# Stack of graph attention and graph aggregation layers over a batch

A Trainium2 kernel in raw Bass, and a series of changes to it. Each change is traced through the code, then its result is given.

Each graph passes through stages A to F and a final store, and `SKEW` sets how many iterations after A each stage runs, so several graphs are in flight at once. `run_iterations` gives every engine the same sequence: a number of peeled iterations, a `Fori` loop of two iterations per trip, and a drain of `DEPTH` iterations. PE does the matmuls and transposes in four rotating `mid_bank` PSUM banks plus two attention and two value banks. ACT, DVE and Pool copy and transform the results, and SP issues the loads, the row broadcasts and the stores. Semaphores that count graphs order the iterations: `done` and `dma_done` compute the count to wait for, and `mid` makes PE wait until the previous owner of a bank has been read.

## The inputs

The reference program's inputs, by name, type and shape:

~~~text
x: float32 [32, 256, 128]
adj: float32 [32, 256, 256]
L0_gnn_fc_w: float32 [128, 1024]
L0_gnn_fc_b: float32 [1024]
L0_gnn_q_w: float32 [128, 1]
L0_gnn_q_b: float32 [1]
L0_gnn_k_w: float32 [128, 1]
L0_gnn_k_b: float32 [1]
L0_gnn_fp_w: float32 [1024, 128]
L0_gnn_fp_b: float32 [128]
L1_gnn_eps: float32 [1]
L1_gnn_W1: float32 [128, 256]
L1_gnn_b1: float32 [256]
L1_gnn_W2: float32 [256, 128]
L1_gnn_b2: float32 [128]
L2_gnn_epsilon: float32 []
L2_gnn_W1: float32 [128, 512]
L2_gnn_b1: float32 [512]
L2_gnn_rms_weight: float32 [512]
L2_gnn_W2: float32 [512, 128]
L2_gnn_b2: float32 [128]
L3_gnn_W: float32 [128, 128]
L3_gnn_a: float32 [4, 64]
~~~

## The kernel

This version passes the check below. Parts that the changes do not touch are left out, as marked.

~~~python
from contextlib import ExitStack
import concourse.bass as bass
from concourse import mybir
ALU = mybir.AluOpType
ACT = mybir.ActivationFunctionType
AX = mybir.AxisListType
F32 = mybir.dt.float32
F16 = mybir.dt.float16
BF16 = mybir.dt.bfloat16
P = 128
H0, H3 = 8, 4
A0, A3 = 0.01, 0.2
D3 = P // H3
HID1, HID2 = 256, 512
LN_EPS, RMS_EPS = 1e-5, 1e-6
CLAMP = 60.0
BIG = 2.0 ** 127
FLOOR = 2.0 ** -80
GV = P + 1
GROUPS = ((0, 3), (3, 6), (6, 8))
UNITS = [(g, nb) for g in range(3) for nb in range(2)]
NO = 2
SKEW = dict(A=0, B=1, P=2, C=3, D=4, E=5, F=6, S=7)
DEPTH = max(SKEW.values())
RING = 8
PHASES = [
    ("A_xT", "A"), ("A_adjT", "A"), ("E_xT", "E"), ("D_agg", "D"), ("E_rows", "E"),
    ("D_h0", "D"), ("F_V", "F"), ("D_h1", "D"), ("A_rows", "A"), ("F_O0", "F"),
    ("E_E", "E"), ("F_O1", "F"), ("C_agg", "C"), ("A_E", "A"), ("F_T", "F"),
    ("D_t0", "D"), ("C_h", "C"), ("D_t1", "D"), ("D_y", "D"), ("C_y", "C"),
]
NMID = 4
ACT0 = (True, True, True, True)
ACT3 = (True, True)
KROW = 32
INDEX = {name: k for k, (name, _) in enumerate(PHASES)}
class Signals:
    def __init__(self, new):
        def each(name, n):
            return [new(f"{name}{k}") for k in range(n)]
        self.weights_loaded = new("weights_loaded")
        self.ident_zero, self.ident_ready = new("ident_zero"), new("ident_ready")
        self.turned, self.turned_read, self.folded = new("turned"), new("turned_read"), new("folded")
        self.zeroed, self.ablk_ready, self.b21_split = new("zeroed"), new("ablk_ready"), new("b21_split")
        self.qk_summed, self.constants_ready = new("qk_summed"), new("constants_ready")
        self.x_loaded, self.adj_loaded = new("x_loaded"), new("adj_loaded")
        self.xT_done, self.xT_ready = new("xT_done"), new("xT_ready")
# ... lines 48 to 51 left out
        self.R_stored, self.R_loaded = new("R_stored"), new("R_loaded")
        self.E_done, self.E_ready = new("E_done"), new("E_ready")
        self.val_done, self.val_ready = each("val_done", 4), each("val_ready", 4)
        self.edge_done, self.weight_ready = each("edge_done", 4), each("weight_ready", 4)
        self.xbias_ready = new("xbias_ready")
        self.attn_done, self.attn_sum, self.attn_read = each("attn_done", 6), each("attn_sum", 6), each("attn_read", 6)
        self.tree1_done, self.tree2_done, self.tree3_done = new("tree1_done"), new("tree2_done"), new("tree3_done")
        self.zsum_ready, self.sg0_ready = new("zsum_ready"), new("sg0_ready")
# ... lines 60 to 74 left out
        self.R3_stored, self.R3_loaded = new("R3_stored"), new("R3_loaded")
        self.E3_done, self.E3_ready = new("E3_done"), new("E3_ready")
        self.V3_done, self.V3_ready = new("V3_done"), new("V3_ready")
        self.edge3_done, self.weight3_ready = each("edge3_done", 2), each("weight3_ready", 2)
        self.out3T_done, self.out3T_ready = each("out3T_done", 2), each("out3T_ready", 2)
        self.out3_done, self.sum3_done, self.out3_read = new("out3_done"), new("sum3_done"), new("out3_read")
        self.out_stored = new("out_stored")
        self.ln = {s: NormSignals(new, s) for s in "TCDF"}
    def freed(self):
        return {"A_xT": self.xT_ready, "A_adjT": self.adjT_ready, "A_rows": self.rows_read, "A_E": self.E_ready,
                "C_agg": self.agg1_ready, "C_h": self.hid1_ready, "C_y": self.ln["C"].y,
                "D_agg": self.agg2_ready, "D_h0": self.sumsq_done[0], "D_h1": self.sumsq_done[1],
                "D_t0": self.silT_ready[0], "D_t1": self.silT_ready[1], "D_y": self.ln["D"].y,
                "E_xT": self.x3T_ready, "E_rows": self.rows3_read, "E_E": self.E3_ready,
                "F_V": self.V3_ready, "F_O0": self.out3T_ready[0], "F_O1": self.out3T_ready[1],
                "F_T": self.out3_read}
class NormSignals:
    def __init__(self, new, s):
        self.y, self.stats, self.mv = new(f"y_{s}"), new(f"stats_{s}"), new(f"mv_{s}")
        self.ve, self.rstd, self.norm = new(f"ve_{s}"), new(f"rstd_{s}"), new(f"norm_{s}")
class Iteration:
    def __init__(self, eng, graphs, number=None, loop=None):
        self.eng, self.graphs, self.number = eng, graphs, number
        self.base, self.kept = loop, {}
    def second(self):
        it = Iteration(self.eng, self.graphs)
        it.base, it.kept, it.shift = self.base, self.kept, 1
        return it
    shift = 0
    def plus(self, c):
        if self.number is not None:
            return self.number + c
        c += self.shift
        if c not in self.kept:
            self.kept[c] = self.eng.snap(self.base + c)
            self.eng.compute_val(self.kept[c])
        return self.kept[c]
    def plus16(self, c):
        if self.number is not None:
            return 16 * (self.number + c)
        c += self.shift
        if ("16", c) not in self.kept:
            self.kept["16", c] = self.eng.snap(self.base * 16 + 16 * c)
            self.eng.compute_val(self.kept["16", c])
        return self.kept["16", c]
    def active(self, stage, back=0):
        return self.number is None or 0 <= self.number - back - SKEW[stage] < self.graphs
    def parity(self, stage):
        i = self.number if self.number is not None else self.shift
        return (i - SKEW[stage]) % 2
    def graph(self, stage):
        return self.plus(-SKEW[stage])
    def slot(self, stage):
        c = -SKEW[stage]
        if self.number is not None:
            return (self.number + c) % RING
        c += self.shift
        if ("slot", c) not in self.kept:
            self.kept["slot", c] = self.eng.snap((self.base + c) % RING)
            self.eng.compute_val(self.kept["slot", c])
        return self.kept["slot", c]
    def had(self, stage, ago):
        return self.number is None or self.number - SKEW[stage] - ago >= 0
    def done(self, stage, ago=0):
        return self.plus(1 - SKEW[stage] - ago)
    def dma_done(self, stage, ago=0):
        return self.plus16(1 - SKEW[stage] - ago)
def run_iterations(eng, graphs, body, dma_waits=()):
    first = SKEW["F"] + 2
    for i in range(first):
        body(Iteration(eng, graphs, number=i))
    with eng.Fori(first // 2, graphs // 2) as pair:
        it = Iteration(eng, graphs, loop=pair * 2)
        for c in range(-DEPTH - 1, 3):
            it.plus(c)
        for stage, ago in dma_waits:
            for c in range(2):
                it.plus16(1 - SKEW[stage] - ago + c)
        body(it)
        body(it.second())
    for i in range(graphs, graphs + DEPTH):
        body(Iteration(eng, graphs, number=i))
def gnn_stack(nc, x, adj, fc_w, fc_b, q_w, q_b, k_w, k_b, fp_w, fp_b,
              eps1, w11, b11, w12, b12, eps2, w21, b21, rms_w, w22, b22, w3, a3, out):
    B, N, D = x.shape
    NB = N // P
    assert D == P and NB == 2 and B % 2 == 0
    with ExitStack() as ctx:
        def sb(name, shape, dt=F32):
            return ctx.enter_context(nc.sbuf_tensor(name, shape, dt))
        def two(name, shape, dt=F32):
            return [sb(f"{name}_{p}", shape, dt) for p in range(2)]
        def bank(name):
            return ctx.enter_context(nc.psum_tensor(name, [P, 512], F32))
        attn_bank = [bank(f"attn_bank{k}") for k in range(NO)]
        val_bank = [bank(f"val_bank{k}") for k in range(2)]
        mid_bank = [bank(f"mid_bank{k}") for k in range(NMID)]
# ... lines 172 to 186 left out
        RMSW = sb("RMSW", [P, HID2])
# ... lines 188 to 201 left out
        E = two("E", [P, NB, 2, H0])
        nE = two("nE", [P, NB, H0])
        R = two("R", [P, H0, N])
        G = two("G", [P, NB, H0, GV])
# ... lines 206 to 209 left out
        T = two("T", [P, NB, H0, P])
# ... lines 211 to 250 left out
        R_dram = nc.dram_tensor("R_dram", [2, H0, N], F32, kind="Internal").ap()
        R3_dram = nc.dram_tensor("R3_dram", [2, H3, N], F32, kind="Internal").ap()
# ... lines 253 to 266 left out
        sig = Signals(lambda name: ctx.enter_context(nc.semaphore(name)))
        freed = sig.freed()
        ln = sig.ln
        LOADS = 21
        with nc.Block() as block:
            @block.sync
            def _(sp):
                def load(dst, src):
                    sp.dma_start(dst, src).then_inc(sig.weights_loaded, 16)
                load(fcw[:, :], fc_w)
                load(fpw[:, :, :], fp_w.rearrange("(h j) e -> j h e", j=P))
# ... lines 278 to 297 left out
            def _(pool):
                nc.gpsimd.memset(ident[:, :], 0.0).then_inc(sig.ident_zero, 1)
                pool.wait_ge(sig.ident_zero, 1)
                nc.gpsimd.affine_select(out=ident[:, :], in_=ident[:, :], compare_op=ALU.not_equal,
                                        fill=1.0, base=0, pattern=[[-1, P]],
                                        channel_multiplier=1).then_inc(sig.ident_ready, 1)
# ... lines 304 to 325 left out
            @block.scalar
            def _(act):
                act.wait_ge(sig.turned, 1)
                for half in range(2):
                    nc.scalar.copy(fcwT[:, 4 * half:4 * half + 4, :].rearrange("p h j -> p (h j)"),
                                   val_bank[half][:, :])
                nc.scalar.copy(w3T[:, :], mid_bank[0][:, 0:P]).then_inc(sig.turned_read, 1)
                act.wait_ge(sig.folded, 1)
                for half in range(2):
                    nc.scalar.copy(Wp[:, 512 * half:512 * half + 512],
                                   mid_bank[1 + half][:, :]).then_inc(sig.constants_ready, 1)
# ... lines 337 to 378 left out
        with nc.Block() as block:
            @block.sync
            def _(sp):
                def load(it):
                    g, p = it.graph("A"), it.parity("A")
                    if it.had("A", 2):
                        sp.wait_ge(sig.xT_done, it.done("A", 2))
                    if it.had("A", 2):
                        sp.wait_ge(sig.xbias_ready, it.done("A", 2))
                    sp.dma_start(x_in[p][:, :, :],
                                 x[g].rearrange("(b p) d -> p b d", p=P)).then_inc(sig.x_loaded, 16)
                    if it.had("A", 2):
                        sp.wait_ge(sig.adjT_done, it.done("A", 2))
                    sp.dma_start(adj_in[p][:, :, :],
                                 adj[g].rearrange("(b p) m -> p b m", p=P)).then_inc(sig.adj_loaded, 16)
                def spread(it, stage, rows, dram, wide, ready, stored, loaded, used):
                    p = it.parity(stage)
                    sp.wait_ge(ready, it.done(stage))
                    sp.dma_start(dram[p], rows[p][:, :]).then_inc(stored, 16)
                    sp.wait_ge(stored, it.dma_done(stage))
                    if it.had(stage, 2):
                        sp.wait_ge(used, it.done(stage, 2))
                    sp.dma_start(wide[p][:, :, :], dram[p].partition_broadcast(P)).then_inc(loaded, 16)
                def store(it):
                    g, p = it.graph("S"), it.parity("S")
                    sp.wait_ge(ln["F"].norm, it.done("S"))
                    sp.dma_start(out[g].rearrange("(b p) d -> p b d", p=P),
                                 x4[p][:, :, :]).then_inc(sig.out_stored, 16)
                def body(it):
                    if it.active("A"):
                        load(it)
                    if it.active("S"):
                        store(it)
                    if it.active("E"):
                        spread(it, "E", row3_R, R3_dram, R3, sig.rowR3_ready, sig.R3_stored,
                               sig.R3_loaded, sig.edge3_done[1])
                    if it.active("A"):
                        spread(it, "A", row_R, R_dram, R, sig.rowR_ready, sig.R_stored,
                               sig.R_loaded, sig.edge_done[3])
                run_iterations(sp, B, body, [("A", 0), ("E", 0)])
                sp.wait_ge(sig.out_stored, 16 * B)
                sp.wait_ge(sig.R_loaded, 16 * B)
                sp.wait_ge(sig.R3_loaded, 16 * B)
            @block.tensor
            def _(pe):
                def mid(it, name):
                    k = INDEX[name]
                    back, j = 0, k
                    while it.number is None or back <= it.number:
                        j -= NMID
                        if j < 0:
                            j, back = j + len(PHASES), back + 1
                        if it.active(PHASES[j][1], back):
                            if it.had(PHASES[j][1], back):
                                pe.wait_ge(freed[PHASES[j][0]], it.done(PHASES[j][1], back))
                            break
                    return mid_bank[k % NMID]
                def turn_x(it, name, src, written, value, done):
                    bank = mid(it, name)
                    pe.wait_ge(written, value)
                    for b in range(NB):
                        mm = pe.transpose(bank[:, b * P:(b + 1) * P], src[:, b, :], ident[:, :])
                    mm.then_inc(done, 1)
                def turn_adj(it):
                    bank, p = mid(it, "A_adjT"), it.parity("A")
                    pe.wait_ge(sig.adj_loaded, it.dma_done("A"))
                    for m in range(NB):
                        for n in range(NB):
                            mm = pe.transpose(bank[:, m * N + n * P:m * N + (n + 1) * P],
                                              adj_in[p][:, n, m * P:(m + 1) * P], ident[:, :])
                    mm.then_inc(sig.adjT_done, 1)
                def values(it, c):
                    m, half, p = c % 2, c // 2, it.parity("B")
                    if c == 0:
                        pe.wait_ge(sig.xT_ready, it.done("B"))
                    if c < 2:
                        if it.had("B", 1):
                            pe.wait_ge(sig.val_ready[c + 2], it.done("B", 1))
                    else:
                        pe.wait_ge(sig.val_ready[c - 2], it.done("B"))
                    pe.matmul(val_bank[c % 2][:, :], xT[p][:, m * P:(m + 1) * P],
                              Wp[:, 512 * half:512 * half + 512], start=True, stop=True).then_inc(sig.val_done[c], 1)
                def rows(it, name, stage, turned, w, ready, done):
                    bank, p = mid(it, name), it.parity(stage)
                    pe.wait_ge(ready, it.done(stage))
                    pe.matmul(bank[0:w.shape[1], 0:N], w[:, :], turned[p][:, :],
                              start=True, stop=True).then_inc(done, 1)
                def turn_E(it, name, stage, src, heads, ready, done):
                    pe.wait_ge(sig.constants_ready, 3)
                    bank = mid(it, name)
                    pe.wait_ge(ready, it.done(stage))
                    for b in range(NB):
                        for t in range(2):
                            k = (b * 2 + t) * heads
                            mm = pe.transpose(bank[:, k:k + heads], src[:, t, b * P:(b + 1) * P],
                                              ident[0:heads, 0:heads])
                    mm.then_inc(done, 1)
                def attend(it, u):
                    (g, n), p = UNITS[u], it.parity("P")
                    if u == 0:
                        for c in range(2):
                            pe.wait_ge(sig.weight_ready[c], it.done("P"))
                            pe.wait_ge(sig.val_ready[c], it.done("P"))
                    if u == 2:
                        for c in range(2, 4):
                            pe.wait_ge(sig.weight_ready[c], it.done("P"))
                            pe.wait_ge(sig.val_ready[c], it.done("P"))
                    if u < NO:
                        if it.had("P", 1):
                            pe.wait_ge(sig.attn_read[len(UNITS) - NO + u], it.done("P", 1))
                    else:
                        pe.wait_ge(sig.attn_read[u - NO], it.done("P"))
                    for h in range(*GROUPS[g]):
                        k = (h - GROUPS[g][0]) * GV
                        for m in range(NB):
                            mm = pe.matmul(attn_bank[u % NO][:, k:k + GV], Wt[p][:, m, h, n * P:(n + 1) * P],
                                           G[p][:, m, h, :], start=m == 0, stop=m == NB - 1)
                    mm.then_inc(sig.attn_done[u], 1)
                def aggregate(it, name, stage, xf, hi, lo, own, norm, split, done):
                    bank, g = mid(it, name), it.slot(stage)
                    pe.wait_ge(norm, it.done(stage))
                    pe.wait_ge(split, it.done(stage))
                    for k, part in enumerate((hi, lo)):
                        for m in range(NB):
                            pe.matmul(bank[:, 0:N], part[:, m, :], adjT[:, g, m, :],
                                      start=k == 0 and m == 0, stop=False)
                    for b in range(NB):
                        mm = pe.matmul(bank[:, b * P:(b + 1) * P], xf[:, b, :], own[:, :],
                                       start=False, stop=b == NB - 1)
                    mm.then_inc(done, 1)
                def hidden1(it):
                    bank = mid(it, "C_h")
                    pe.wait_ge(sig.agg1_ready, it.done("C"))
                    for j in range(HID1 // P):
                        mm = pe.matmul(bank[:, j * N:(j + 1) * N], W11[:, j * P:(j + 1) * P], agg1T[:, :],
                                       start=True, stop=True)
                    mm.then_inc(sig.hid1_done, 1)
                def project1(it):
                    bank = mid(it, "C_y")
                    pe.wait_ge(sig.hid1_ready, it.done("C"))
                    for b in range(NB):
                        for j in range(HID1 // P):
                            mm = pe.matmul(bank[:, b * P:(b + 1) * P], hid1T[:, j, b * P:(b + 1) * P],
                                           W12[:, j, :], start=j == 0, stop=j == HID1 // P - 1)
                    mm.then_inc(sig.y1_done, 1)
                def hidden2(it, b):
                    bank = mid(it, f"D_h{b}")
                    pe.matmul(bank[:, :], ones[:, :], B21[:, :], start=True, stop=False)
                    pe.wait_ge(sig.agg2_ready, it.done("D"))
                    pe.matmul(bank[:, :], agg2T[:, b * P:(b + 1) * P], W21[:, :],
                              start=False, stop=True).then_inc(sig.hid2_done[b], 1)
                def turn_sil(it, b):
                    bank = mid(it, f"D_t{b}")
                    pe.wait_ge(sig.sil_done[b], it.done("D"))
                    for j in range(HID2 // P):
                        mm = pe.transpose(bank[:, j * P:(j + 1) * P], tanh2[:, b, j * P:(j + 1) * P], ident[:, :])
                    mm.then_inc(sig.silT_done[b], 1)
                def project2(it):
                    bank = mid(it, "D_y")
                    for b in range(NB):
                        pe.wait_ge(sig.silT_ready[b], it.done("D"))
                        for j in range(HID2 // P):
                            mm = pe.matmul(bank[:, b * P:(b + 1) * P], silT[:, b, j, :], W22[:, j, :],
                                           start=j == 0, stop=j == HID2 // P - 1)
                    mm.then_inc(sig.y2_done, 1)
                def values3(it):
                    bank, p = mid(it, "F_V"), it.parity("F")
                    pe.wait_ge(sig.x3T_ready, it.done("F"))
                    for m in range(NB):
                        mm = pe.matmul(bank[:, m * P:(m + 1) * P], x3T[p][:, m * P:(m + 1) * P], W3[:, :],
                                       start=True, stop=True)
                    mm.then_inc(sig.V3_done, 1)
                def attend3(it, j):
                    bank = mid(it, f"F_O{j}")
                    if j == 0:
                        pe.wait_ge(sig.V3_ready, it.done("F"))
                        for m in range(NB):
                            pe.wait_ge(sig.weight3_ready[m], it.done("F"))
                    for k in range(2):
                        for m in range(NB):
                            mm = pe.matmul(bank[0:D3 + 1, k * N:(k + 1) * N], V3[:, m, 2 * j + k, :],
                                           Wt3[:, m, 2 * j + k, :], start=m == 0, stop=m == NB - 1)
                    mm.then_inc(sig.out3T_done[j], 1)
# ... lines 562 to 573 left out
                def body(it):
                    a, b, p, c, d, e, f = (it.active(s) for s in "ABPCDEF")
                    if a:
                        turn_x(it, "A_xT", x_in[it.parity("A")],
                               sig.x_loaded, it.dma_done("A"), sig.xT_done)
                        turn_adj(it)
                    if p:
                        attend(it, 0)
                    if e:
                        turn_x(it, "E_xT", x3[it.parity("E")],
                               ln["D"].norm, it.done("E"), sig.x3T_done)
                    if d:
                        aggregate(it, "D_agg", "D", x2, x2_hi, x2_lo, self2, ln["C"].norm, sig.x2_split,
                                  sig.agg2_done)
                    if b:
# ... lines 589 to 613 left out
                    if c:
                        aggregate(it, "C_agg", "C", x1, x1_hi, x1_lo, self1, ln["T"].norm, sig.x1_split,
                                  sig.agg1_done)
                    if a:
# ... lines 618 to 640 left out
            def _(act):
                def copy_out(it, stage, done, dst, src, ready):
                    act.wait_ge(done, it.done(stage))
                    nc.scalar.copy(dst, src).then_inc(ready, 1)
                def bank(name):
                    return mid_bank[INDEX[name] % NMID]
                def values(it, c):
                    m, half, p = c % 2, c // 2, it.parity("B")
                    act.wait_ge(sig.val_done[c], it.done("B"))
                    nc.scalar.copy(G[p][:, m, 4 * half:4 * half + 4, 0:P],
                                   val_bank[c % 2][:, :].rearrange("p (h e) -> p h e", e=P)
                                   ).then_inc(sig.val_ready[c], 1)
                def exponentials(it, stage, slope, row, row_R, row_E, read, stored, ready, E_ready):
                    p = it.parity(stage)
                    act.wait_ge(read, it.done(stage))
                    if it.had(stage, 2):
                        act.wait_ge(stored, it.dma_done(stage, 2))
                    nc.scalar.activation(row_R[p][:, :], row[:, 0, :], ACT.Exp, scale=1.0 - slope).then_inc(ready, 1)
                    nc.scalar.activation(row_E[:, 0, :], row[:, 1, :], ACT.Exp)
                    nc.scalar.activation(row_E[:, 1, :], row[:, 1, :], ACT.Exp, scale=slope).then_inc(E_ready, 1)
                def relu1(it):
                    act.wait_ge(sig.hid1_done, it.done("C"))
                    for j in range(HID1 // P):
                        last = nc.scalar.activation(hid1T[:, j, :], bank("C_h")[:, j * N:(j + 1) * N],
                                                    ACT.Relu, bias=B11[:, j:j + 1])
                    last.then_inc(sig.hid1_ready, 1)
                def squares(it, b):
                    act.wait_ge(sig.hid2_done[b], it.done("D"))
                    if it.had("D", 1):
                        act.wait_ge(sig.gate_done[b], it.done("D", 1))
                    nc.scalar.copy(hid2[:, b, :], bank(f"D_h{b}")[:, :]).then_inc(sig.hid2_ready[b], 1)
                    nc.scalar.activation(tanh2[:, b, :], bank(f"D_h{b}")[:, :], ACT.Square,
                                         accum_out=sumsq[:, b:b + 1]).then_inc(sig.sumsq_done[b], 1)
                def edges(it, c):
                    m, half, p = c % 2, c // 2, it.parity("B")
                    if not ACT0[c]:
                        return
                    act.wait_ge(sig.R_loaded, it.dma_done("B"))
                    act.wait_ge(sig.E_ready, it.done("B"))
                    if it.had("B", 2):
                        act.wait_ge(sig.attn_done[5], it.done("B", 2))
                    for h in range(4 * half, 4 * half + 4):
                        last = nc.scalar.activation(Wt[p][:, m, h, :], R[p][:, h, :], ACT.Relu,
                                                    scale=E[p][:, m, 0, h:h + 1], bias=nE[p][:, m, h:h + 1])
                    last.then_inc(sig.edge_done[c], 1)
                def edges3(it, m):
                    p = it.parity("F")
                    if not ACT3[m]:
                        return
                    act.wait_ge(sig.R3_loaded, it.dma_done("F"))
                    act.wait_ge(sig.E3_ready, it.done("F"))
                    if it.had("F", 1):
                        act.wait_ge(sig.out3T_done[1], it.done("F", 1))
                    for h in range(H3):
                        last = nc.scalar.activation(Wt3[:, m, h, :], R3[p][:, h, :], ACT.Relu,
                                                    scale=E3[p][:, m, 0, h:h + 1], bias=nE3[p][:, m, h:h + 1])
                    last.then_inc(sig.edge3_done[m], 1)
                def columns(it, stage, name, E, nE, heads, turned, ready):
                    p = it.parity(stage)
                    act.wait_ge(turned, it.done(stage))
                    src = bank(name)[:, 0:NB * 2 * heads].rearrange("p (b t h) -> p b t h", b=NB, t=2)
                    nc.scalar.copy(E[p][:, :, :, :], src)
                    nc.scalar.mul(nE[p][:, :, :], src[:, :, 1, :], -1.0).then_inc(ready, 1)
                def tanhs(it, b):
                    act.wait_ge(sig.half_done, it.done("D"))
                    act.wait_ge(sig.gate_done[b], it.done("D"))
                    nc.scalar.activation(tanh2[:, b, :], gate[:, b, :], ACT.Tanh,
                                         scale=half_rms[:, b:b + 1]).then_inc(sig.tanh_done[b], 1)
                def tanh0(it):
                    act.wait_ge(sig.zsum_ready, it.done("C"))
                    nc.scalar.activation(sg0[:, :, :], zsum[:, :, :], ACT.Tanh, scale=0.5).then_inc(sig.sg0_ready, 1)
                def body(it):
                    a, b, p, c, d, e, f = (it.active(s) for s in "ABPCDEF")
                    if a:
                        copy_out(it, "A", sig.xT_done, xT[it.parity("A")][:, :], bank("A_xT")[:, 0:N], sig.xT_ready)
                        copy_out(it, "A", sig.adjT_done,
                                 adjT[:, it.slot("A"), :, :],
# ... lines 718 to 720 left out
                    if e:
                        copy_out(it, "E", sig.x3T_done, x3T[it.parity("E")][:, :], bank("E_xT")[:, 0:N],
                                 sig.x3T_ready)
                    if d:
# ... lines 725 to 755 left out
                    if e:
                        columns(it, "E", "E_E", E3, nE3, H3, sig.E3_done, sig.E3_ready)
                    if f:
                        copy_out(it, "F", sig.out3T_done[1], out3T[:, 1, :], bank("F_O1")[0:D3 + 1, :],
# ... lines 760 to 764 left out
                    if a:
                        columns(it, "A", "A_E", E, nE, H0, sig.E_done, sig.E_ready)
                    if b:
                        values(it, 2)
# ... lines 769 to 776 left out
                    if b:
                        edges(it, 3)
                        values(it, 3)
                run_iterations(act, B, body, [("A", 2), ("E", 2), ("B", 0), ("F", 0)])
            @block.vector
            def _(dve):
                def bank(name):
                    return mid_bank[INDEX[name] % NMID]
                def limits(it):
                    g = it.slot("A")
                    dve.wait_ge(sig.adjT_ready, it.done("A"))
                    nc.vector.tensor_scalar(limit[:, g, :, :], adjT[:, g, :, :], BIG, FLOOR,
                                            ALU.mult, ALU.add).then_inc(sig.limit_ready, 1)
# ... lines 790 to 800 left out
                def weights(it, c):
                    m, half, p, g = c % 2, c // 2, it.parity("B"), it.slot("B")
                    if c == 0:
                        dve.wait_ge(sig.limit_ready, it.done("B"))
                        dve.wait_ge(sig.E_ready, it.done("B"))
                    if ACT0[c]:
                        dve.wait_ge(sig.edge_done[c], it.done("B"))
# ... lines 808 to 824 left out
                def weights3(it, m):
                    p, g = it.parity("F"), it.slot("F")
                    dve.wait_ge(sig.E3_ready, it.done("F"))
                    if ACT3[m]:
                        dve.wait_ge(sig.edge3_done[m], it.done("F"))
# ... lines 830 to 846 left out
                def normalise(it, u):
                    (g, n), p = UNITS[u], it.parity("P")
                    lo, hi = GROUPS[g]
                    if u == 0:
                        if it.had("P", 2):
                            dve.wait_ge(sig.zsum_ready, it.done("P", 2))
                    dve.wait_ge(sig.attn_done[u], it.done("P"))
                    o = attn_bank[u % NO][:, 0:(hi - lo) * GV].rearrange("p (h e) -> p h e", e=GV)
                    nc.vector.reciprocal(rden[:, n, lo:hi], o[:, :, P]).then_inc(sig.attn_sum[u], 1)
                    dve.wait_ge(sig.attn_sum[u], it.done("P"))
                    nc.vector.tensor_tensor(T[p][:, n, lo:hi, :], o[:, :, 0:P],
                                            rden[:, n, lo:hi].unsqueeze(2).broadcast_to([P, hi - lo, P]),
                                            ALU.mult).then_inc(sig.attn_read[u], 1)
                def statistics(it, s, stage):
                    dve.wait_ge(ln[s].y, it.done(stage))
                    for b in range(NB):
                        last = nc.vector.bn_stats(stats[s][:, b, :], y[s][:, b, :])
                    last.then_inc(ln[s].stats, 1)
                def moments(it, s, stage):
                    dve.wait_ge(sig.constants_ready, 3)
                    dve.wait_ge(ln[s].stats, it.done(stage))
                    for b in range(NB):
                        last = nc.vector.bn_aggr(mv[s][:, b, :], stats[s][:, b, :])
                    last.then_inc(ln[s].mv, 1)
                def norm(it, s, stage, dst):
                    dve.wait_ge(ln[s].rstd, it.done(stage))
                    for b in range(NB):
                        last = nc.vector.tensor_scalar(dst[:, b, :], y[s][:, b, :], mv[s][:, b, 0:1],
                                                       rstd[s][:, b:b + 1], ALU.subtract, ALU.mult)
                    last.then_inc(ln[s].norm, 1)
                def residual0(it):
                    p = it.parity("C")
                    dve.wait_ge(sig.sg0_ready, it.done("C"))
                    nc.vector.scalar_tensor_tensor(out=y["T"][:, :, :], in0=sg0[:, :, :], scalar=0.5,
                                                   in1=x_half[p][:, :, :], op0=ALU.mult,
                                                   op1=ALU.add).then_inc(ln["T"].y, 1)
                def residual1(it):
                    dve.wait_ge(sig.y1_done, it.done("C"))
                    dve.wait_ge(sig.x1b_ready, it.done("C"))
                    nc.vector.tensor_tensor(y["C"][:, :, :],
                                            bank("C_y")[:, 0:N].rearrange("p (b e) -> p b e", b=NB),
                                            x1b[:, :, :], ALU.add).then_inc(ln["C"].y, 1)
                def silu2(it, b):
                    dve.wait_ge(sig.tanh_done[b], it.done("D"))
                    nc.vector.scalar_tensor_tensor(out=tanh2[:, b, :], in0=tanh2[:, b, :], scalar=1.0,
                                                   in1=gate[:, b, :], op0=ALU.add,
                                                   op1=ALU.mult).then_inc(sig.sil_done[b], 1)
                def residual2(it):
                    dve.wait_ge(sig.y2_done, it.done("D"))
                    dve.wait_ge(sig.x2b_ready, it.done("D"))
                    for b in range(NB):
                        last = nc.vector.scalar_tensor_tensor(
                            out=y["D"][:, b, :], in0=bank("D_y")[:, b * P:(b + 1) * P],
                            scalar=half_rms[:, b:b + 1], in1=x2b[:, b, :], op0=ALU.mult, op1=ALU.add)
                    last.then_inc(ln["D"].y, 1)
                def residual3(it):
                    p = it.parity("F")
# ... lines 904 to 913 left out
                    nc.vector.tensor_tensor(y["F"][:, :, :], out3[:, :, :], x3[p][:, :, :],
                                            ALU.add).then_inc(ln["F"].y, 1)
                def body(it):
                    a, b, p, c, d, e, f = (it.active(s) for s in "ABPCDEF")
# ... lines 918 to 993 left out
            def _(pool):
                def head_sum(it):
                    t = T[it.parity("C")]
                    pool.wait_ge(sig.attn_read[5], it.done("C"))
                    nc.gpsimd.tensor_tensor(t[:, :, 0:4, :], t[:, :, 0:4, :], t[:, :, 4:8, :],
                                            ALU.add).then_inc(sig.tree1_done, 1)
# ... lines 1000 to 1008 left out
                def x_terms(it):
                    p = it.parity("B")
                    pool.wait_ge(sig.constants_ready, 3)
                    if it.had("B", 2):
                        pool.wait_ge(ln["T"].y, it.done("B", 2))
                    pool.wait_ge(sig.x_loaded, it.dma_done("B"))
                    nc.gpsimd.tensor_scalar(x_half[p][:, :, :], x_in[p][:, :, :], 0.5, 1.0, ALU.add, ALU.mult)
                    nc.gpsimd.tensor_tensor(x_bias[p][:, :, :], x_in[p][:, :, :],
                                            bias0[:, :].unsqueeze(1).broadcast_to([P, NB, P]),
                                            ALU.add).then_inc(sig.xbias_ready, 1)
                def rsqrt_var(it, s, stage):
                    pool.wait_ge(sig.constants_ready, 3)
                    pool.wait_ge(ln[s].mv, it.done(stage))
                    nc.gpsimd.tensor_scalar(ve[s][:, :], mv[s][:, :, 1], LN_EPS, 1.0, ALU.add,
                                            ALU.mult).then_inc(ln[s].ve, 1)
                    pool.wait_ge(ln[s].ve, it.done(stage))
                    nc.gpsimd.tensor_tensor(rstd[s][:, :], ve[s][:, :], minus_half[:, :],
                                            ALU.pow).then_inc(ln[s].rstd, 1)
                def split(it, stage, src, hi, lo, agg_done, norm_done, hi_done, done):
                    pool.wait_ge(sig.constants_ready, 3)
                    pool.wait_ge(norm_done, it.done(stage))
                    if it.had(stage, 1):
                        pool.wait_ge(agg_done, it.done(stage, 1))
                    nc.gpsimd.tensor_copy(hi[:, :, :], src[:, :, :]).then_inc(hi_done, 1)
                    pool.wait_ge(hi_done, it.done(stage))
                    nc.gpsimd.tensor_tensor(lo[:, :, :], src[:, :, :], hi[:, :, :], ALU.subtract).then_inc(done, 1)
                def add_bias(it, stage, dst, src, bias, y_done, done):
                    if it.had(stage, 1):
                        pool.wait_ge(y_done, it.done(stage, 1))
                    nc.gpsimd.tensor_tensor(dst[:, :, :], src[:, :, :],
                                            bias[:, :].unsqueeze(1).broadcast_to([P, NB, P]),
                                            ALU.add).then_inc(done, 1)
                def gates(it, b):
                    pool.wait_ge(sig.hid2_ready[b], it.done("D"))
                    if it.had("D", 1):
                        pool.wait_ge(sig.sil_done[b], it.done("D", 1))
                    nc.gpsimd.tensor_tensor(gate[:, b, :], hid2[:, b, :], RMSW[:, :],
                                            ALU.mult).then_inc(sig.gate_done[b], 1)
                def rsqrt_rms(it):
                    pool.wait_ge(sig.constants_ready, 3)
                    if it.had("D", 1):
                        pool.wait_ge(ln["D"].y, it.done("D", 1))
                    for b in range(NB):
                        pool.wait_ge(sig.sumsq_done[b], it.done("D"))
# ... lines 1053 to 1061 left out
                def body(it):
                    a, b, p, c, d, e, f = (it.active(s) for s in "ABPCDEF")
                    if c:
                        head_sum(it)
                    if d:
                        gates(it, 0)
                    if c:
                        rsqrt_var(it, "T", "C")
                    if d:
                        gates(it, 1)
                        rsqrt_rms(it)
                    if c:
                        split(it, "C", x1, x1_hi, x1_lo, sig.agg1_done, ln["T"].norm, sig.x1_hi_done, sig.x1_split)
                        add_bias(it, "C", x1b, x1, B12, ln["C"].y, sig.x1b_ready)
                    if b:
                        x_terms(it)
                    if d:
                        add_bias(it, "D", x2b, x2, B22, ln["D"].y, sig.x2b_ready)
                    if f:
                        rsqrt_var(it, "F", "F")
                    if d:
                        rsqrt_var(it, "D", "D")
                    if c:
                        rsqrt_var(it, "C", "C")
                        split(it, "C", x2, x2_hi, x2_lo, sig.agg2_done, ln["C"].norm, sig.x2_hi_done, sig.x2_split)
                run_iterations(pool, B, body, [("B", 0)])
_INS = ["x", "adj", "L0_gnn_fc_w", "L0_gnn_fc_b", "L0_gnn_q_w", "L0_gnn_q_b", "L0_gnn_k_w", "L0_gnn_k_b",
# ... lines 1089 to 1091 left out
def kernel(**inputs):
# ... lines 1093 to 1103 left out
    for name in _INS:
# ... lines 1105 to 1108 left out
        args.append(nc.dram_tensor(f"in_{name}_dram", a.shape, _mybir.dt.from_np(a.dtype), kind="ExternalInput").ap())
    out = nc.dram_tensor("out_dram", inputs["x"].shape, _mybir.dt.float32, kind="ExternalOutput").ap()
# ... lines 1111 to 1114 left out
~~~

## The check

Each version is built for the chip and then run in the instruction-level simulator with its race detector on. The run must end, and the outputs must be finite and agree with the reference within bounds. A version can fail by a data race (a PSUM bank conflict among them), a semaphore race, a deadlock, NaN or inf, wrong values, a read of memory that it has not written, or a refusal by the build. The simulator fills memory that was never written with NaN and refuses most reads of bytes that still belong to an earlier tile.

## Change 1, to the kernel above

~~~diff
--- before.py
+++ after.py
@@ -20,7 +20,7 @@
 GROUPS = ((0, 3), (3, 6), (6, 8))
 UNITS = [(g, nb) for g in range(3) for nb in range(2)]
 NO = 2
-SKEW = dict(A=0, B=1, P=2, C=3, D=4, E=5, F=6, S=7)
+SKEW = dict(A=0, B=1, P=2, C=3, D=4, E=5, F=6)
 DEPTH = max(SKEW.values())
 RING = 8
 PHASES = [
@@ -400,21 +400,21 @@
                         sp.wait_ge(used, it.done(stage, 2))
                     sp.dma_start(wide[p][:, :, :], dram[p].partition_broadcast(P)).then_inc(loaded, 16)
                 def store(it):
-                    g, p = it.graph("S"), it.parity("S")
-                    sp.wait_ge(ln["F"].norm, it.done("S"))
+                    g, p = it.graph("F"), it.parity("F")
+                    sp.wait_ge(ln["F"].norm, it.done("F"))
                     sp.dma_start(out[g].rearrange("(b p) d -> p b d", p=P),
                                  x4[p][:, :, :]).then_inc(sig.out_stored, 16)
                 def body(it):
                     if it.active("A"):
                         load(it)
-                    if it.active("S"):
-                        store(it)
                     if it.active("E"):
                         spread(it, "E", row3_R, R3_dram, R3, sig.rowR3_ready, sig.R3_stored,
                                sig.R3_loaded, sig.edge3_done[1])
                     if it.active("A"):
                         spread(it, "A", row_R, R_dram, R, sig.rowR_ready, sig.R_stored,
                                sig.R_loaded, sig.edge_done[3])
+                    if it.active("F"):
+                        store(it)
                 run_iterations(sp, B, body, [("A", 0), ("E", 0)])
                 sp.wait_ge(sig.out_stored, 16 * B)
                 sp.wait_ge(sig.R_loaded, 16 * B)
~~~

The S stage is removed from `SKEW`, so `DEPTH` becomes 6, and SP now issues `store` for stage F at the end of the same iteration's body. Two things are to be checked: whether nothing that the F-stage `norm` needs in an iteration depends on SP work placed after `store`'s wait on `ln["F"].norm`, and whether the shorter drain in `run_iterations` still stores every graph's `x4`.

In iteration i, SP now issues `load` for A, `spread` for E, `spread` for A and last `store`, which waits for `ln["F"].norm` at i - 5. Apart from `exponentials`, whose `stored` wait looks two graphs back, the other engines' printed waits on SP's transfers in that iteration are `x_loaded` and `adj_loaded` up to 16(i + 1), `R_loaded` at 16i for B and `R3_loaded` at 16(i - 5) for F. The first two come from this body's `load`. The other two come from the spreads of iteration i - 1. The spreads themselves wait on this iteration's rows and on `edge_done[3]` or `edge3_done[1]` of iteration i - 1. Nothing that leads to the norm stands behind `store`, so no circle forms.

`DEPTH` is now 6, so the drain is `range(graphs, graphs + DEPTH)` and ends at graphs + 5. There F handles graph graphs - 1, which `active` accepts. F therefore runs in iterations 6 to graphs + 5, exactly graphs times, and `out_stored` reaches the final `16 * B`. `first` stays 8, and `Fori` starts at 4, which is iteration 8. Every `x4` is stored once.

Verdict: it passes the check.

Result: the version passed the check.

## Change 2, on top of change 1

~~~diff
--- before.py
+++ after.py
@@ -20,7 +20,7 @@
 GROUPS = ((0, 3), (3, 6), (6, 8))
 UNITS = [(g, nb) for g in range(3) for nb in range(2)]
 NO = 2
-SKEW = dict(A=0, B=1, P=2, C=3, D=4, E=5, F=6)
+SKEW = dict(A=0, B=1, P=2, C=3, D=4, E=5, F=6, S=7)
 DEPTH = max(SKEW.values())
 RING = 8
 PHASES = [
@@ -140,7 +140,7 @@
     def dma_done(self, stage, ago=0):
         return self.plus16(1 - SKEW[stage] - ago)
 def run_iterations(eng, graphs, body, dma_waits=()):
-    first = SKEW["F"] + 2
+    first = DEPTH + 2
     for i in range(first):
         body(Iteration(eng, graphs, number=i))
     with eng.Fori(first // 2, graphs // 2) as pair:
~~~

`SKEW` regains an entry `S=7` while `store` stays in stage F, and the peeled iteration count becomes `DEPTH + 2`. Two things are to be checked: whether the peeled `range(first)` and the `Fori` starting at `first // 2` run each iteration exactly once on every engine, and whether the drain up to `graphs + DEPTH` issues no work beyond the last graph's stage F.

With `S=7` back, `DEPTH` is 7 and `first` is 9. The peel covers iterations 0 to 8, and `Fori` starts at 9 // 2 = 4, which is iteration 8 again. Stage E raises `x3T_done` once per iteration from 5 on, so the first pass of 8 brings it to 4. In the second pass ACT's `copy_out` waits for `it.done("E")`, 8 + 1 - 5 = 4, which already holds. It reads `bank("E_xT")`, index 2, without a new transpose.

The last owner of `mid_bank[2]` in the first pass is `D_y`, index 18. `project2` writes it on PE and raises `y2_done`, for which DVE's `residual2` waits and no printed ACT line does. ACT can read while PE writes, a collision by the skill's page "PSUM — Partial Sum Buffer". The doubled store of `out[2]` is a second fault, but SP leaves its first pass only after `ln["F"].norm` reaches 3, on which no printed ACT line waits.

The drain's extra iteration, graphs + 6, gives F the index graphs, so it issues nothing.

Verdict: it fails with a data race.

Result: the version failed with a data race.

~~~text
PsumBankConflict: PSUM bank conflict (core 0): Activation READ(mid_bank2) and the earlier PE WRITE(mid_bank2) both use PSUM bank 6, partitions 0-31, and nothing orders them: the earlier instruction is PE instruction #666 and engine Activation is only synchronized with PE instructions through #658. Two engines may not access one 2048-byte PSUM bank within the same 32-partition quadrant at the same time, reads included and whether or not their bytes overlap (here partitions 0-127 on PE and 0-127 on Activation): the bank is one single-ported RAM per partition and the hardware does not arbitrate. On trn2 the NEFF runs to completion and NRT reports TRAINIUM_NC_ERROR_TYPE_PSUM_COLLISION (NRT_EXEC_COMPLETED_WITH_ERR, code 1004), a colliding read can return corrupted data and a colliding Activation or DVE write is mostly dropped; measured for every pairing of a PE write, an Activation read or write and a DVE read or write in one block, clean across quadrants and across banks. Order the two with a semaphore wait, or put them on different banks. (neuron-cc's scheduler fences such pairs, in a pass concourse does not run; Tile serializes the accesses to each PSUM bank.)
[cut]
~~~

## Change 3, to the kernel above

~~~diff
--- before.py
+++ after.py
@@ -485,7 +485,7 @@
                             pe.wait_ge(sig.val_ready[c], it.done("P"))
                     if u < NO:
                         if it.had("P", 1):
-                            pe.wait_ge(sig.attn_read[len(UNITS) - NO + u], it.done("P", 1))
+                            pe.wait_ge(sig.attn_read[u + NO], it.done("P", 1))
                     else:
                         pe.wait_ge(sig.attn_read[u - NO], it.done("P"))
                     for h in range(*GROUPS[g]):
~~~

Before units 0 and 1 of a graph, `attend` now waits for the previous graph's `attn_read[2]` and `attn_read[3]` instead of `attn_read[4]` and `attn_read[5]`. Two things are to be checked: whether `normalise` has finished reading unit 4 from `attn_bank[0]` before unit 0 overwrites it, and whether it has finished reading unit 5 from `attn_bank[1]` before unit 1 overwrites it.

Units 0, 2 and 4 use `attn_bank[0]`. For unit 4 of graph 0, in iteration 2, PE takes the `else` branch and waits for `attn_read[2]` at `it.done("P")`, which is 1. Then it writes the bank, and `normalise` reads it twice, in `nc.vector.reciprocal` and in the multiply that raises `attn_read[4]`. For unit 0 of graph 1, in iteration 3, PE now waits for `attn_read[2]` at `it.done("P", 1)`, 3 + 1 - 2 - 1 = 1. That is the count it passed before writing unit 4, so the wait holds nothing back. The other printed PE waits ahead of unit 0 in that iteration are `x_loaded`, `adj_loaded`, `weight_ready`, `val_ready` and the signals in `freed`. `normalise` raises none of them, and no printed line places any of them after the reads of unit 4. The `start=m == 0` matmul can write `attn_bank[0]` while DVE reads unit 4 from it, two engines on one bank and quadrant.

Units 1, 3 and 5 use `attn_bank[1]`. Unit 1 waits for `attn_read[3]`, which PE passed before unit 5, so the same fault stands there. Unit 0 is issued first and meets it first.

Verdict: it fails with a data race.

Result: the version failed with a data race.

~~~text
PsumBankConflict: PSUM bank conflict (core 0): PE WRITE(attn_bank0) and the earlier DVE READ(attn_bank0) both use PSUM bank 0, partitions 0-31, and nothing orders them: the earlier instruction is DVE instruction #83 and engine PE is only synchronized with DVE instructions through #74. Two engines may not access one 2048-byte PSUM bank within the same 32-partition quadrant at the same time, reads included and whether or not their bytes overlap (here partitions 0-127 on DVE and 0-127 on PE): the bank is one single-ported RAM per partition and the hardware does not arbitrate. On trn2 the NEFF runs to completion and NRT reports TRAINIUM_NC_ERROR_TYPE_PSUM_COLLISION (NRT_EXEC_COMPLETED_WITH_ERR, code 1004), a colliding read can return corrupted data and a colliding Activation or DVE write is mostly dropped; measured for every pairing of a PE write, an Activation read or write and a DVE read or write in one block, clean across quadrants and across banks. Order the two with a semaphore wait, or put them on different banks. (neuron-cc's scheduler fences such pairs, in a pass concourse does not run; Tile serializes the accesses to each PSUM bank.)
[cut]
~~~
